# A change to a kernel

A Trainium2 kernel in raw Bass. Each change is traced through the code before it is run; then its result is given, and at the end why.

## The inputs

The reference program's inputs, by name, type and shape:

~~~text
x: float32 [8, 512, 512]
ctx_1024: float32 [8, 120, 512]
g_xattn: float32 [1]
g_ffn: float32 [1]
L0_xattn_Wq: float32 [512, 512]
L0_xattn_bq: float32 [512]
L0_xattn_Wk: float32 [512, 512]
L0_xattn_bk: float32 [512]
L0_xattn_Wv: float32 [512, 512]
L0_xattn_bv: float32 [512]
L0_xattn_We: float32 [8, 512, 512]
L0_xattn_be: float32 [8, 512]
L0_xattn_Wo: float32 [512, 512]
L0_xattn_bo: float32 [512]
L0_ffn_w_gate: float32 [512, 8]
L0_ffn_w_expert: float32 [512, 512]
L0_ffn_b_expert: float32 [512]
~~~

## The kernel

This version passes the check below. Parts that the changes do not touch are left out, as marked.

~~~python
from contextlib import ExitStack
import concourse.bass as bass
from concourse import mybir
F32 = mybir.dt.float32
F32R = mybir.dt.float32r
F16 = mybir.dt.float16
BF16 = mybir.dt.bfloat16
U32 = mybir.dt.uint32
ALU = mybir.AluOpType
ACT = mybir.ActivationFunctionType
AX = mybir.AxisListType
P = 128
B, S, D = 8, 512, 512
SK = 120
H, DK = 16, 32
NE = 8
CAP = 100
NT = S // P
NK = D // P
# ... lines 20 to 25 stand in the diff
STACK = 3 * DK + 1
ROW_GROUPS = ((0, 1), (2, 3, 4), (5, 6, 7))
ACT_STACKS = ((2, 0), (2, 1))
STACK_DMAS = 3 * HJ - len(ACT_STACKS)
FAR = 1.0e6
def build(nc, x, ctx, g_xattn, g_ffn, Wq, bq, Wk, bk, Wv, bv, We, be, Wo, bo, w_gate, w_expert, b_expert, out):
    assert x.shape == (B, S, D) and ctx.shape == (B, SK, D) and H * DK == D
    x_rows = x.rearrange("b (t p) d -> b p t d", p=P)
    out_rows = out.rearrange("b (t p) d -> b p t d", p=P)
    out_flat = out.rearrange("b s d -> (b s) d")
    k_scratch = nc.dram_tensor("k_scratch", (B, 3 * DK, HJ, NK * SK), F16, kind="Internal").ap()
    with ExitStack() as st:
        def sb(name, shape, dt):
            return st.enter_context(nc.sbuf_tensor(name, shape, dt))
# ... lines 40 to 50 stand in the diff
        ident = sb("ident", [P, P], F32)
        tri = sb("tri", [P, P], BF16)
        ones_bf = sb("ones_bf", [P, P], BF16)
        den_sel = sb("den_sel", [SK, NK, DK], F32)
        head_sel = sb("head_sel", [P, NK, P], F32R)
        gate_sum = sb("gate_sum", [P, NE], F32)
# ... lines 57 to 60 left out
        tanh_g = sb("tanh_g", [P, 2], F32)
        mix_scale = sb("mix_scale", [P, 1], F32)
        neg_half = sb("neg_half", [P, NT], F32)
        t_half = sb("t_half", [CAP, NE], F32)
        ones_col = sb("ones_col", [P, 1], F32)
        place_iota = sb("place_iota", [P, CAP], F32)
        token_iota = sb("token_iota", [P, NT], F32)
        rank8 = sb("rank8", [P, NT, NE], F32)
        table = sb("table", [CAP, 2, NE], F32)
# ... lines 70 to 74 left out
        with ExitStack() as pro:
            def pb(name, shape, dt):
                return pro.enter_context(nc.sbuf_tensor(name, shape, dt))
            raw = [pb(f"raw{i}", [P, NK, D], F32) for i in range(3)]
            w_sum = pb("w_sum", [P, NK, D], F32)
            woT = pb("woT", [P, NK, D], F32)
            be_sb = pb("be_sb", [NE, D], F32)
            bo_bc = pb("bo_bc", [P, D], F32)
# ... lines 83 to 108 stand in the diff
        neg_max = sb("neg_max", [P, NT, NK, HJ], F32)
        shift = sb("shift", [H, S], F16)
        l_max = sb("l_max", [P, NT], F32)
        l_sub = sb("l_sub", [P, NT, NE], F32)
        l_exp = sb("l_exp", [P, NT, NE], F32)
        ranked = sb("ranked", [P, NT, NE], F32)
# ... lines 115 to 117 left out
        gate = sb("gate", [P, NT], F32)
        place_all = sb("place_all", [P, NT, NE], F32)
        place = sb("place", [P, NT], F32)
        place_hot = sb("place_hot", [P, NT, CAP], F32)
        token = sb("token", [P, NT], F32)
        entry = sb("entry", [P, NT, 2, NE], F32)
# ... lines 124 to 132 stand in the diff
        t_rstd = sb("t_rstd", [CAP, NE], F32)
        ps = st.enter_context(nc.psum_tensor("ps", [P, 8, 512], F32))
        quad = ps[:, 0:4, :]
        num_b, den_b, g0_b, g1_b = (ps[:, i, :] for i in range(4, 8))
        pair_b = (g1_b, g0_b)
        s_const = sem("s_const")
# ... lines 139 to 141 left out
        s_setv = sem("s_setv")
        s_tanh = sem("s_tanh")
        s_wt = {n: [sem(f"s_{n}{i}") for i in range(NK)] for n in ("wkT", "wvT", "wqT", "woT")}
# ... lines 145 to 151 left out
        s_x = [sem(f"s_xload{i}") for i in range(NX)]
# ... lines 153 to 159 left out
        s_xlo = sem("s_xlo")
# ... lines 161 to 183 left out
        s_mix = sem("s_mix")
        s_xbias = sem("s_xbias")
        s_x1 = sem("s_x1")
# ... lines 187 to 194 left out
        s_lp = sem("s_lp")
# ... lines 196 to 201 left out
        s_pl = sem("s_pl")
        s_plr = sem("s_plr")
        s_en = sem("s_en")
        s_tb = sem("s_tb")
        s_tab = sem("s_tab")
        s_tail = sem("s_tail")
# ... lines 208 to 213 stand in the diff
        s_tbn = sem("s_tbn")
        s_tmv = sem("s_tmv")
        s_tve = sem("s_tve")
        s_trs = sem("s_trs")
        s_txn = sem("s_txn")
        s_tt = sem("s_tt")
# ... lines 220 to 226 left out
        s_x2l = sem("s_x2l")
        s_lm = sem("s_lm")
        s_lc = sem("s_lc")
# ... lines 230 to 234 left out
        def unit(name, pe, needs=(), act=None, dve=None):
# ... lines 236 to 239 left out
            if late:
                bank = (4, 5, 5, 4, 7)[i - late[0]]
                before = next(u["done"] for u in reversed(units) if u["bank_no"] == bank)
            else:
                bank, before = i % 8, units[i - 8]["done"] if i >= 8 else []
            units.append(dict(pe=pe, needs=list(needs), free=before, bank=ps[:, bank, :], bank_no=bank,
                              act=act, dve=dve, done=done))
            made[name] = done
        def needs_of(*names):
            return [w for n in names for w in made[n]]
        def copy_evac(i, dst, view):
            if i % 2 == 0:
                return dict(act=lambda e, b: e.activation(dst, view(b), ACT.Copy))
            return dict(dve=lambda e, b: e.tensor_copy(dst, view(b)))
# ... lines 254 to 260 stand in the diff
                    ins = e.transpose(b[0:rows, i * cols:(i + 1) * cols], src_of(i), ident[0:cols, 0:cols])
                return ins
            return pe
        consts = [(s_set, 2)]
        unit("bias", turn(lambda i: bias_rows[:, :], 1, 2 * NK, P), consts + [(s_bqk, 16 * 2)],
             dve=lambda e, b: e.tensor_scalar(bias_cols[:, :], b[:, 0:2 * NK], QK_SCALE, None, ALU.mult))
        slots = [r_[:, :, :] for r_ in raw] + [xb[:, 2, :, :], xb[:, 3, :, :]]
        slot_of = {"wkT": 0, "wvT": 1, "wqT": 2, "woT": 3, "we0": 4,
# ... lines 269 to 272 left out
        def ctx_unit(b_):
            unit(("ctxT", b_), turn(lambda i: ctx_raw[:, b_, i * P:(i + 1) * P], NK, SK, P),
                 consts + [(s_ctx[b_], 16)],
                 **pair_evac(ctxT_hi[:, :, b_ * SK:(b_ + 1) * SK], ctxT_lo[:, :, b_ * SK:(b_ + 1) * SK],
                             lambda b: b[:, 0:NK * SK].rearrange("p (k s) -> p k s", k=NK), 1.0))
        def weight_units(name, whole=None, pair=None, scale=1.0):
            for i in range(NK):
                pe = turn(lambda k, i=i: slots[slot_of[name]][:, i, k * P:(k + 1) * P], NK, P, P)
                cols = slice(i * P, (i + 1) * P)
                view = lambda b: b.rearrange("p (k s) -> p k s", k=NK)
                if pair is None:
                    evac = copy_evac(i, whole[:, :, cols], view)
                else:
                    evac = pair_evac(pair[0][:, :, cols], pair[1][:, :, cols], view, scale)
                unit((name, i), pe, consts + [(s_wt[name][i], 16)], **evac)
        def products3(e, out_, a, b):
            steps = [(k, pa, pb_) for k in range(NK) for pa, pb_ in ((0, 0), (0, 1), (1, 0))]
            for i, (k, pa, pb_) in enumerate(steps):
                ins = e.matmul(out_, a(pa, k), b(pb_, k), start=(i == 0), stop=(i == len(steps) - 1))
            return ins
        def k_units(half):
            lo_b, hi_b = half * HALF, (half + 1) * HALF
            for g in range(NK):
                def pe(e, b, g=g):
                    return products3(e, b[:, 0:HALF * SK],
                                     lambda p, k: (wkT_hi, wkT_lo)[p][:, k, g * P:(g + 1) * P],
                                     lambda p, k: (ctxT_hi, ctxT_lo)[p][:, k, lo_b * SK:hi_b * SK])
                unit(("k", half, g), pe,
                     needs_of(*[("wkT", k) for k in range(NK)], *[("ctxT", b_) for b_ in range(lo_b, hi_b)], "bias"),
                     act=lambda e, b, g=g: e.activation(
                         k_hi[:, lo_b:hi_b, g, :], b[:, 0:HALF * SK].rearrange("p (b s) -> p b s", s=SK),
                         ACT.Identity, bias=bias_cols[:, NK + g:NK + g + 1]),
                     dve=lambda e, b, g=g: e.scalar_tensor_tensor(
                         out=k_lo[:, lo_b:hi_b, g, :], in0=b[:, 0:HALF * SK].rearrange("p (b s) -> p b s", s=SK),
                         scalar=bias_cols[:, NK + g:NK + g + 1], in1=k_hi[:, lo_b:hi_b, g, :],
                         op0=ALU.add, op1=ALU.subtract))
        def v_unit(b_):
            def pe(e, b):
                return products3(e, b[0:SK, :], lambda p, k: (ctxT_hi, ctxT_lo)[p][:, k, b_ * SK:(b_ + 1) * SK],
# ... lines 312 to 318 stand in the diff
                    ins = e.matmul(b[:, k:k + 1], be_sb[:, k * P:(k + 1) * P], ones_col[0:NE, :],
                                   start=True, stop=True)
                return ins
            unit("be_col", col, [(s_const, 16 * N_CONST), (s_set, 4)],
                 dve=lambda e, b: e.tensor_scalar(be_col[:, :], b[:, 0:NK], 1.0 / NE, None, ALU.mult))
        def mix_units():
            def row(e, b):
                for k in range(NK):
                    ins = e.matmul(b[:, :], be_col[:, k:k + 1].to_broadcast([P, P]), woT[:, k, :],
                                   start=(k == 0), stop=(k == NK - 1))
                return ins
            unit("mix_bias", row, needs_of("be_col", *[("woT", k) for k in range(NK)]) + [(s_const, 16 * N_CONST)],
                 dve=lambda e, b: e.tensor_tensor(mix_bias[:, :], b[:, :], bo_bc[:, :], ALU.add))
            for k in range(NK):
                def pe(e, b, k=k):
                    for o in range(NK):
                        ins = e.matmul(b[:, :], w_sum[:, o, k * P:(k + 1) * P], woT[:, o, :],
                                       start=(o == 0), stop=(o == NK - 1))
                    return ins
                unit(("mix", k), pe, needs_of(*[("woT", o) for o in range(NK)]) + [(s_ws, NE - 1)]
# ... lines 339 to 345 stand in the diff
            ctx_unit(b_)
# ... lines 347 to 353 stand in the diff
        be_unit()
        for b_ in range(B):
            v_unit(b_)
        N_FIRST = len(units)
        FIRST_ACT = sum(u["act"] is not None for u in units)
        FIRST_DVE = sum(u["dve"] is not None for u in units)
# ... lines 360 to 364 left out
        last_turn = {n: 1 + max(i for i, u in enumerate(units) if u["done"] == made[(n, NK - 1)])
                     for n in ("wkT", "wvT", "wqT", "woT")}
# ... lines 367 to 375 left out
        def ok(b):
            return 0 <= b < B
        def run(over, order):
            for r in over:
                for step, ahead, arg in order:
                    if ok(r + ahead):
                        step(r + ahead, arg)
        tail_uses = [("row", 0), ("row", 1), ("row", 2), ("x2", 0), ("x2", 1), ("x2", 2), ("x2", 3), ("logits", 0),
                     ("row", 3), ("row", 4), ("row", 5), ("row", 6), ("row", 7)]
        def tail_bank(kind, i):
            return pair_b[tail_uses.index((kind, i)) % 2]
        def tail_bank_free(e, kind, i):
            n = tail_uses.index((kind, i))
            if n < 2:
                e.wait_ge(s_x1, 4 * (B - 1) + 3 + n)
                return
            kind, i = tail_uses[n - 2]
            if kind == "row":
                e.wait_ge(s_thi, i + 1)
                e.wait_ge(s_tlo, i + 1)
            elif kind == "x2":
                e.wait_ge(s_x2e, 4 * (B - 1) + i + 1)
                e.wait_ge(s_x2h, i + 1)
                e.wait_ge(s_x2l, i + 1)
            else:
                e.wait_ge(s_lpe, B)
        def places_bank(b):
            return pair_b[0] if b == B - 3 else den_b
        def table_bank(b):
            return pair_b[1] if b == B - 4 else pair_b[0] if b == B - 3 else num_b
        def x_bank(t):
            return pair_b[(0, 0, 1, 0)[t]]
        def x2_bank(b, t):
            return pair_b[(t + 1) % 2] if b < B - 1 else tail_bank("x2", t)
# ... lines 410 to 413 left out
        def _(e):
# ... lines 415 to 424 left out
            for b_ in range(B):
                load(ctx_raw[:, b_, :], ctx[b_], s_ctx[b_])
            load(gates[:, 0:1], g_xattn.partition_broadcast(P), s_gates)
            load(gates[:, 1:2], g_ffn.partition_broadcast(P), s_gates)
            load_tiles("wvT", Wv)
            load_tiles("wqT", Wq)
            load(bv_bc[:, :], bv.partition_broadcast(SK), s_const)
            load(bo_bc[:, :], bo.partition_broadcast(P), s_const)
            load(be_sb[:, :], be, s_const)
            e.wait_ge(s_setv, 1)
# ... lines 435 to 437 left out
            load(xb[:, 0, :, :], x_rows[0], s_x[0])
            for ex in range(NE):
# ... lines 440 to 449 left out
                if ex == 2:
                    load(xb[:, 1, :, :], x_rows[1], s_x[1])
            e.wait_ge(s_ws, 5)
            load(xb[:, 2, :, :], x_rows[2], s_x[2])
            first_units_over(e)
            e.wait_ge(s_setv, SETV - 1)
            for r in range(-1, B):
                if ok(r + 1):
# ... lines 458 to 461 left out
                    for j in range(HJ):
                        load(k_diag[j * DK:(j + 1) * DK, :, j * SK:(j + 1) * SK],
                             k_scratch[r + 1, 0:DK, j, :].rearrange("d (g s) -> d g s", g=NK), s_kd)
                if 1 <= r < B:
                    e.wait_ge(s_x1, 4 * r)
                    load(out_rows[r - 1], xb[:, (r - 1) % NX, :, :], s_st)
                if 0 <= r <= B - 3:
                    if ok(r - 1):
                        e.wait_ge(s_st, 16 * r)
                        e.wait_ge(s_x2n, 4 * r)
                    if ok(r + 3):
                        load(xb[:, (r + 3) % NX, :, :], x_rows[r + 3], s_x[(r + 3) % NX])
                    else:
                        load(xb[:, (r + 3) % NX, :, :], w_expert.rearrange("(k p) n -> p k n", p=P), s_we)
                if ok(r + 1):
# ... lines 477 to 491 left out
            for t in range(NT):
                e.wait_ge(s_lo, t + 1)
                load(out_rows[B - 1][:, t, :], xb[:, (B - 1) % NX, t, :], s_ls)
# ... lines 495 to 497 left out
        def _(e):
            def mm(out_, a, b, start=True, stop=True, **kw):
                return e.matmul(out_, a, b, start=start, stop=stop, **kw)
            def prepare(_, i):
# ... lines 502 to 504 left out
                u["pe"](e, u["bank"]).then_inc(s_pt, 1)
# ... lines 506 to 508 left out
            def parts3(bank, a_hi, a_lo, b_hi, b_lo, hi_wait=None, lo_wait=None, steps_of=slice(None)):
                steps = [(a_hi(k), b(k), hi_wait, k) for k in range(NK) for b in (b_hi, b_lo)]
                steps += [(a_lo(k), b_hi(k), lo_wait, k) for k in range(NK)]
                for i, (a, b, wait, k) in list(enumerate(steps))[steps_of]:
                    if wait:
                        e.wait_ge(wait[0], wait[1] + k + 1)
                    ins = mm(bank, a, b, start=(i == 0), stop=(i == len(steps) - 1))
                return ins
            def x_turn(b, t):
# ... lines 518 to 520 left out
                if t in (0, 2):
                    if ok(b - 2):
                        e.wait_ge(s_x1, 4 * (b - 2) + 3 + t // 2)
                    elif ok(b - 1):
# ... lines 525 to 528 left out
                if t % 2:
                    e.wait_ge(s_xhi, 4 * b + (t + 1) // 2)
                    e.wait_ge(s_xlo, 4 * b + (t + 1) // 2)
                for k in range(NK):
                    ins = e.transpose(x_bank(t)[:, k * P:(k + 1) * P], xn[:, t, k * P:(k + 1) * P], ident[:, :])
                ins.then_inc(s_xt, 1)
            def scores(b, g):
                if g == 0:
                    e.wait_ge(s_setv, SETV)
# ... lines 538 to 545 left out
                for j in range(HJ):
                    ins = mm(quad[0:SK, j, :], k_stack[0:STACK, b % 2, j, g * SK:(g + 1) * SK],
                             q_stack[0:STACK, j, g, :])
                ins.then_inc(s_sc, 1)
            def values(b, g):
# ... lines 551 to 558 left out
                for j in range(HJ):
                    row = slice(j * DK, (j + 1) * DK)
                    col = g * P + j * DK
                    mm(num_b[row, :], v_all[:, b, col:col + DK], probs[:, g % 2, j, :])
                for j in range(HJ):
                    row = slice(j * DK, (j + 1) * DK)
                    ins = mm(den_b[row, :], den_sel[:, g, :], probs[:, g % 2, j, :], start=(g == 0), stop=(g == NK - 1))
                ins.then_inc(s_val, 1)
            def x2_turn(b, t):
# ... lines 568 to 573 left out
                elif t < 2:
                    if ok(b + 2):
                        e.wait_ge(s_xhi, 4 * (b + 2) + t + 3)
                        e.wait_ge(s_xlo, 4 * (b + 2) + t + 3)
                else:
                    e.wait_ge(s_x2e, 4 * b + t - 1)
                for k in range(NK):
                    ins = e.transpose(x2_bank(b, t)[:, k * P:(k + 1) * P], xn[:, t, k * P:(k + 1) * P], ident[:, :])
                ins.then_inc(s_x2t, 1)
            def partial_logits(b, _):
# ... lines 584 to 586 left out
                for k in range(NK):
                    ins = mm(part_bank(b)[k * DK:(k + 1) * DK, :], wg[:, k, :], x2nT[:, k, :])
                ins.then_inc(s_lp, 1)
            def logits(b, _):
                e.wait_ge(s_lpe, b + 1)
                if ok(b + 1):
# ... lines 593 to 596 left out
                for t in range(NT):
                    ins = mm(num_b[:, t * NE:(t + 1) * NE], partT[:, t * P:(t + 1) * P], gate_sum[:, :])
                ins.then_inc(s_lg, 1)
            def q_tile(b, g):
                if g == 0:
                    e.wait_ge(s_xhi, 4 * b + 4)
                    e.wait_ge(s_xlo, 4 * b + 4)
                    if ok(b - 2):
                        e.wait_ge(s_x2e, 4 * (b - 2) + 4)
                elif g == 1:
                    if ok(b - 2):
# ... lines 608 to 612 left out
                parts3(pair_b[g % 2], lambda k: wqT_hi[:, k, col], lambda k: wqT_lo[:, k, col],
                       lambda k: xnT_hi[:, k, :], lambda k: xnT_lo[:, k, :]).then_inc(s_q, 1)
            def max_scores(b, g):
# ... lines 616 to 621 left out
                for t in range(NT):
                    ins = mm(quad[:, t, 0:HJ * SK], q_hi[:, g, t * P:(t + 1) * P], k_diag[:, g, :])
                ins.then_inc(s_ms, 1)
            def spread_rden(b, g):
                bank = (den_b, num_b)[g % 2]
                e.wait_ge(s_rhi, b + 1)
                e.wait_ge(s_rlo, b + 1)
                if g < 2:
                    e.wait_ge(s_num, 4 * b + 4)
                    if ok(b - 1):
# ... lines 632 to 634 left out
                mm(bank, head_sel[:, g, :], rden_hi[:, :], stop=False)
                mm(bank, head_sel[:, g, :], rden_lo[:, :], start=False).then_inc(s_bc, 1)
            def mix_steps(b, t, steps_of):
                tok = slice(t * P, (t + 1) * P)
                return parts3(pair_b[t % 2], lambda k: attn_hi[:, k, tok], lambda k: attn_lo[:, k, tok],
                              lambda k: mixT_hi[:, k, :], lambda k: mixT_lo[:, k, :],
                              (s_ahi, 4 * b), (s_alo, 4 * b), steps_of)
            def mix_high(b, t):
                if t < 2:
                    if ok(b + 1):
# ... lines 645 to 650 left out
                else:
                    e.wait_ge(s_x1, 4 * b + t - 1)
                mix_steps(b, t, slice(0, 2 * NK))
            def mix_low(b, t):
                mix_steps(b, t, slice(2 * NK, 3 * NK)).then_inc(s_mix, 1)
            def max_turn(b, _):
                e.wait_ge(s_mx, 4 * b + 4)
                if ok(b - 1):
# ... lines 659 to 662 left out
                if ok(b - 3):
                    e.wait_ge(s_plr, b - 2)
                for t in range(NT):
                    ins = e.transpose(den_b[0:H, t * P:(t + 1) * P], neg_max[:, t, :, :], ident[:, :])
                ins.then_inc(s_mt, 1)
            def places(b, _):
                e.wait_ge(s_ch, b + 1)
                e.wait_ge(s_plr, b)
                if b == B - 3:
                    e.wait_ge(s_x1, 4 * (B - 1))
# ... lines 673 to 675 left out
                bank = places_bank(b)[:, 0:NT * NE]
                mm(bank, tri[:, :], ch, stop=False)
                mm(bank, ones_bf[:, :], base_cnt[:, b % 2, :, :].rearrange("p t e -> p (t e)"),
                   start=False).then_inc(s_pl, 1)
            def table_rows(b, _):
# ... lines 681 to 684 left out
                elif b == B - 4:
                    e.wait_ge(s_x1, 4 * (B - 1))
# ... lines 687 to 691 left out
                for t in range(NT):
                    ins = mm(table_bank(b)[0:CAP, 0:2 * NE], place_hot[:, t, :],
                             entry[:, t, :, :].rearrange("p w e -> p (w e)"), start=(t == 0), stop=(t == NT - 1))
                ins.then_inc(s_tb, 1)
            def late_unit(i):
                return prepare, 1, N_FIRST + i
            run([-1], [
# ... lines 699 to 703 left out
            run(range(0, B - 1), [
# ... lines 705 to 714 left out
            run([B - 1], [
# ... lines 716 to 725 left out
            def row_turn(_, x_):
                e.wait_ge(s_txn, x_ + 1)
                tail_bank_free(e, "row", x_)
                for k in range(NK):
                    ins = e.transpose(tail_bank("row", x_)[:, k * P:k * P + CAP], row_n[:, x_ % 4, k * P:(k + 1) * P],
                                      ident[0:CAP, 0:CAP])
                ins.then_inc(s_tt, 1)
            def row_product(_, x_):
# ... lines 734 to 737 left out
                tok = slice((x_ % 4) * P, (x_ % 4) * P + CAP)
                parts3(quad[0:CAP, x_ % 4, :], lambda k: xnT_hi[:, k, tok], lambda k: xnT_lo[:, k, tok],
                       lambda k: wqT_hi[:, k, :], lambda k: wqT_lo[:, k, :]).then_inc(s_tmm, 1)
            def last_product(_, t):
                e.wait_ge(s_x2h, t + 1)
                e.wait_ge(s_x2l, t + 1)
                e.wait_ge(s_to, t + 5)
                tok = slice(t * P, (t + 1) * P)
                parts3(quad[:, t, :], lambda k: attn_hi[:, k, tok], lambda k: mixT_lo[:, k, tok],
                       lambda k: wqT_hi[:, k, :], lambda k: wqT_lo[:, k, :]).then_inc(s_lm, 1)
            run([B - 1], [
# ... lines 749 to 756 left out
        def _(e):
            def act(out_, in_, func=ACT.Copy, **kw):
                return e.activation(out_, in_, func, **kw)
# ... lines 760 to 768 left out
            def prepare(_, i):
                u = units[i]
                if u["act"] is not None:
                    e.wait_ge(s_pt, i + 1)
                    u["act"](e, u["bank"]).then_inc(s_pa, 1)
            for i in range(N_FIRST):
                prepare(0, i)
                for half in range(2):
                    if i >= 4 and units[i - 4]["done"] == made[("k", half, NK - 1)]:
                        store_k(half)
# ... lines 779 to 785 stand in the diff
                e.wait_ge(s_xt, 4 * b + t + 1)
                e.wait_ge(s_q, 4 * b)
                act(xnT_hi[:, :, t * P:(t + 1) * P], x_bank(t).rearrange("p (k s) -> p k s", k=NK)).then_inc(s_xhi, 1)
            def rden_high(b, _):
                e.wait_ge(s_rec, b + 1)
                e.wait_ge(s_bc, 4 * b)
                act(rden_hi[:, :], rden[:, :]).then_inc(s_rhi, 1)
            def shift_row(b, _):
                e.wait_ge(s_mt, b + 1)
                e.wait_ge(s_rsh, 16 * b)
                act(shift[:, :], den_b[0:H, :], scale=1.0 / SHIFT_UNIT).then_inc(s_sh, 1)
            def attn_high(b, g):
                e.wait_ge(s_at, 4 * b + g + 1)
                e.wait_ge(s_mix, 4 * b)
                act(attn_hi[:, g, :], attn[:, g, :]).then_inc(s_ahi, 1)
            def exp(b, g):
# ... lines 802 to 805 left out
                act(probs[:, g % 2, :, :], quad[0:SK, :, :], ACT.Exp,
                    scale=1.0 / (QK_SCALE * QK_SCALE * float(DK) ** 0.5)).then_inc(s_ex, 1)
            def q_high(b, g):
# ... lines 809 to 811 left out
                act(q_hi[:, g, :], pair_b[g % 2], ACT.Identity, bias=bias_cols[:, g:g + 1]).then_inc(s_qhi, 1)
# ... lines 813 to 816 left out
                act(q_stack[part * DK:(part + 1) * DK, j, :, :],
                    q_hi[j * DK:(j + 1) * DK, :, :]).then_inc(s_rsk, 1)
            def value_out(b, g):
                e.wait_ge(s_val, 4 * b + g + 1)
                e.wait_ge(s_ahi, 4 * b)
                e.wait_ge(s_alo, 4 * b)
                act(attn[:, g, :], num_b).then_inc(s_num, 1)
            def x2_out(b, t):
                e.wait_ge(s_x2t, 4 * b + t + 1)
                e.wait_ge(s_mix, 4 * b + 4)
                act(x2nT[:, :, t * P:(t + 1) * P], x2_bank(b, t).rearrange("p (k s) -> p k s", k=NK)).then_inc(s_x2e, 1)
            def part_out(b, _):
                e.wait_ge(s_lp, b + 1)
                e.wait_ge(s_lg, b)
                act(partT[:, :], part_bank(b)).then_inc(s_lpe, 1)
            def gate_exp(b, _):
                e.wait_ge(s_lsub, b + 1)
# ... lines 834 to 840 stand in the diff
                e.wait_ge(s_tt, x_ + 1)
                if x_ >= 4:
                    e.wait_ge(s_tmm, x_ - 3)
                act(xnT_hi[:, :, (x_ % 4) * P:(x_ % 4) * P + CAP],
                    tail_bank("row", x_).rearrange("p (k s) -> p k s", k=NK)[:, :, 0:CAP]).then_inc(s_thi, 1)
            def x2_high(b, t):
                e.wait_ge(s_x2t, 4 * b + t + 1)
                e.wait_ge(s_mix, 4 * B)
                act(attn_hi[:, :, t * P:(t + 1) * P],
                    tail_bank("x2", t).rearrange("p (k s) -> p k s", k=NK)).then_inc(s_x2h, 1)
            late_unit = lambda i: (prepare, 1, N_FIRST + i)
            run([-1], [
# ... lines 853 to 856 left out
            run(range(0, B - 1), [
# ... lines 858 to 865 left out
            run([B - 1], [
# ... lines 867 to 872 left out
                (part_out, 0, 0), (row_high, 0, 3), (row_high, 0, 4), (gate_exp, 0, 0),
                (row_high, 0, 5), (row_high, 0, 6), (row_high, 0, 7),
            ])
        @block.vector
        def _(e):
            e.memset(wg[:, :, :], 0.0).then_inc(s_setv, 1)
# ... lines 879 to 885 stand in the diff
                              ident[:, g::DK].unsqueeze(2).to_broadcast([P, HJ, DK])).then_inc(s_setv, 1)
            e.tensor_reduce(gate_sum[:, :], ident[:, :].rearrange("p (k c) -> p c k", k=NK)[:, 0:NE, :],
                            AX.X, ALU.add).then_inc(s_setv, 1)
            def stats1(b, t):
                e.wait_ge(s_x[b % NX], 16 * (b // NX + 1))
                if b:
                    e.wait_ge(s_mv1, 4 * b)
                e.bn_stats(bn_raw[:, 0, t, :], xb[:, b % NX, t, :]).then_inc(s_bn1, 1)
# ... lines 894 to 897 left out
            def prepare(_, i):
                u = units[i]
                if u["dve"] is not None:
# ... lines 901 to 903 left out
                    u["dve"](e, u["bank"]).then_inc(s_pv, 1)
            def normalise1(b, t):
                e.wait_ge(s_rs1, b + 1)
                e.wait_ge(s_mv1, 4 * b + 4)
                if ok(b - 3):
                    e.wait_ge(s_x2t, 4 * (b - 3) + t + 1)
                if ok(b - 1):
                    e.wait_ge(s_xt, 4 * (b - 1) + t + 1)
                e.tensor_scalar(xn[:, t, :], xb[:, b % NX, t, :], mv[:, b % 2, t, 0:1], rstd[:, b % 2, t:t + 1],
                                ALU.subtract, ALU.mult).then_inc(s_xn, 1)
            for i in range(N_FIRST):
# ... lines 915 to 919 left out
                if units[i]["done"] == made[("v", 5)]:
                    e.wait_ge(s_pt, CTX_TURNED)
                    e.memset(k_diag[:, :, :], 0.0).then_inc(s_setv, 1)
# ... lines 923 to 925 left out
            def scale_bias(_, __):
                e.wait_ge(s_tanh, 2)
                e.wait_ge(*made["mix_bias"][0])
                e.tensor_scalar(mix_bias[:, :], mix_bias[:, :], tanh_g[:, 0:1], None, ALU.mult).then_inc(s_setv, 1)
            def x_lo(b, t):
# ... lines 931 to 937 stand in the diff
                e.wait_ge(s_rlo, b)
                e.reciprocal(rden[:, :], den_b).then_inc(s_rec, 1)
            def rden_low(b, _):
                e.wait_ge(s_rhi, b + 1)
                e.wait_ge(s_rec, b + 1)
                e.tensor_tensor(rden_lo[:, :], rden[:, :], rden_hi[:, :].bitcast(F32), ALU.subtract).then_inc(s_rlo, 1)
            def divide(b, g):
                e.wait_ge(s_bc, 4 * b + g + 1)
                e.tensor_tensor(attn[:, g, :], (den_b, num_b)[g % 2], attn[:, g, :], ALU.mult).then_inc(s_at, 1)
            def x1_tile(b, t):
# ... lines 948 to 954 stand in the diff
                e.bn_stats(bn_raw[:, 1, t, :], xb[:, b % NX, t, :]).then_inc(s_bn2, 1)
            def moments2(b, _):
                e.wait_ge(s_x2n, 4 * b)
                for t in range(NT):
                    e.wait_ge(s_bn2, 4 * b + t + 1)
                    e.bn_aggr(mv[:, 2, t, :], bn_raw[:, 1, t, :]).then_inc(s_mv2, 1)
            def normalise2(b, t):
                e.wait_ge(s_rs2, b + 1)
                e.wait_ge(s_mv2, 4 * b + 4)
                if ok(b - 1):
                    e.wait_ge(s_x2t, 4 * (b - 1) + t + 1)
                e.wait_ge(s_xt, 4 * min(b + 2, B - 1) + t + 1)
                e.tensor_scalar(xn[:, t, :], xb[:, b % NX, t, :], mv[:, 2, t, 0:1], rstd[:, 2, t:t + 1],
                                ALU.subtract, ALU.mult).then_inc(s_x2n, 1)
            def q_low(b, g):
                e.wait_ge(s_qhi, 4 * b + g + 1)
                e.scalar_tensor_tensor(out=q_lo[:, g, :], in0=pair_b[g % 2], scalar=bias_cols[:, g:g + 1],
                                       in1=q_hi[:, g, :], op0=ALU.add, op1=ALU.subtract).then_inc(s_qlo, 1)
            def maxima(b, g):
                e.wait_ge(s_ms, 4 * b + g + 1)
                e.wait_ge(s_mt, b)
                e.tensor_reduce(neg_max[:, :, g, :], quad[:, :, 0:HJ * SK].rearrange("p t (j s) -> p t j s", j=HJ),
                                AX.X, ALU.max, negate=True).then_inc(s_mx, 1)
            steps = [0]
            def link(ins):
                steps[0] += 1
                ins.then_inc(s_g, 1)
# ... lines 982 to 984 left out
            def logit_gap(b, _):
# ... lines 986 to 988 left out
                e.tensor_tensor(l_sub[:, :, :], lg, wide(l_max[:, :]), ALU.subtract).then_inc(s_lsub, 1)
            def choose(b, _):
                e.wait_ge(s_lsub, b + 1)
                flat = "p t e -> p (t e)"
                link(e.scalar_tensor_tensor(out=ranked[:, :, :].rearrange(flat), in0=l_sub[:, :, :].rearrange(flat),
                                            scalar=0.0, in1=rank8[:, :, :].rearrange(flat),
                                            op0=ALU.is_equal, op1=ALU.mult))
                link(e.tensor_reduce(top_rank[:, :], ranked[:, :, :], AX.X, ALU.max))
                link(e.tensor_tensor(choice[:, :, :], ranked[:, :, :], wide(top_rank[:, :]), ALU.is_equal))
                for t in range(NT):
                    nxt = base_cnt[:, b % 2, t + 1, :] if t + 1 < NT else base_cnt[:, (b + 1) % 2, 0, :]
                    link(e.tensor_tensor(nxt, base_cnt[:, b % 2, t, :], choice[:, t, :], ALU.add))
                e.wait_ge(s_lexp, b + 1)
                link(e.tensor_reduce(l_sum[:, :], l_exp[:, :, :], AX.X, ALU.add))
                e.reciprocal(gate[:, :], l_sum[:, :]).then_inc(s_ch, 1)
            def read_places(b, _):
# ... lines 1005 to 1007 left out
                e.tensor_tensor(place_all[:, :, :], pl, choice[:, :, :], ALU.mult).then_inc(s_plr, 1)
                e.wait_ge(s_plr, b + 1)
                link(e.tensor_reduce(place[:, :], place_all[:, :, :], AX.X, ALU.add))
            def enter(b, _):
# ... lines 1012 to 1015 left out
                link(e.tensor_scalar(token[:, :], token_iota[:, :], float(b * S), None, ALU.add))
                e.tensor_tensor(entry[:, :, 0, :], choice[:, :, :], wide(token[:, :]), ALU.mult)
                e.tensor_tensor(entry[:, :, 1, :], choice[:, :, :], wide(gate[:, :]), ALU.mult).then_inc(s_en, 1)
            def add_table(b, _):
# ... lines 1020 to 1022 left out
                tab = table[:, :, :].rearrange(flat)
                e.tensor_tensor(tab, table_bank(b)[0:CAP, 0:2 * NE], tab, ALU.add).then_inc(s_tab, 1)
            late_unit = lambda i: (prepare, 1, N_FIRST + i)
            run([-1], [
# ... lines 1027 to 1032 left out
            run(range(0, B - 1), [
# ... lines 1034 to 1041 left out
                (stats2, 0, 0), (stats2, 0, 1), (x1_tile, 0, 2), (normalise1, 2, 0),
                (normalise1, 2, 1), (normalise1, 2, 2), (x_lo, 2, 0), (x1_tile, 0, 3), (normalise1, 2, 3),
            ])
            def row_index(_, __):
                e.wait_ge(s_tab, B - 1)
                link(e.tensor_scalar(far[:, :], table[:, 0, :], 0.0, FAR, ALU.is_equal, ALU.mult))
# ... lines 1048 to 1053 stand in the diff
                    e.bn_stats(t_bn[:, x_, :], rows[:, x_, :]).then_inc(s_tbn, 1)
                for x_ in ROW_GROUPS[n]:
                    e.wait_ge(s_tbn, x_ + 1)
                    e.bn_aggr(t_mv[:, x_, :], t_bn[:, x_, :]).then_inc(s_tmv, 1)
            def row_norm(_, x_):
                n = 1 + [x_ in group for group in ROW_GROUPS].index(True)
# ... lines 1060 to 1062 left out
                    e.wait_ge(s_tt, x_ - 3)
                e.tensor_scalar(row_n[:, x_ % 4, :], rows[:, x_, :], t_mv[:, x_, 0:1], t_rstd[:, x_:x_ + 1],
                                ALU.subtract, ALU.mult).then_inc(s_txn, 1)
            def row_lo(_, x_):
                e.wait_ge(s_thi, x_ + 1)
                if x_ >= 4:
# ... lines 1069 to 1075 stand in the diff
                e.wait_ge(s_row, 2)
                e.wait_ge(s_tail, 16)
                e.scalar_tensor_tensor(out=rows[:, x_, :], in0=rden[0:CAP, :], scalar=coef[:, x_:x_ + 1],
                                       in1=rows[:, x_, :], op0=ALU.mult, op1=ALU.add).then_inc(s_tb1, 1)
# ... lines 1080 to 1098 stand in the diff
                e.wait_ge(s_x2n, 4 * b + t + 1)
                row = xb[:, b % NX, t, :]
                e.scalar_tensor_tensor(out=row, in0=rden[:, :], scalar=last_coef[:, t:t + 1], in1=row,
                                       op0=ALU.mult, op1=ALU.add).then_inc(s_lb, 1)
# ... lines 1103 to 1110 stand in the diff
                (normalise2, -1, 1), (choose, -2, 0), (normalise2, -1, 2), (normalise2, -1, 3),
                (add_table, -3, 0), (read_places, -2, 0), (enter, -2, 0),
                (reciprocal, 0, 0), (add_table, -2, 0), (rden_low, 0, 0), (logit_gap, -1, 0), (divide, 0, 0),
                (divide, 0, 1), (divide, 0, 2), (divide, 0, 3), (choose, -1, 0), (x1_tile, 0, 0),
                (read_places, -1, 0), (enter, -1, 0), (x1_tile, 0, 1), (add_table, -1, 0), (row_index, 0, 0),
# ... lines 1116 to 1130 left out
        def _(e):
            n = [0]
            def made_const(ins):
                n[0] += 1
                ins.then_inc(s_set, 1)
# ... lines 1136 to 1146 left out
            made_const(e.iota(place_iota[:, :], pattern=[[1, CAP]], base=1, channel_multiplier=0,
# ... lines 1148 to 1152 left out
            made_const(e.memset(table[:, :, :], 0.0))
# ... lines 1154 to 1156 left out
            def rsqrt(done_mv, s_ve, s_rs, mean_var, tmp, dst, half_c):
                e.tensor_scalar(tmp, mean_var, EPS, None, ALU.add).then_inc(s_ve, 1)
                e.wait_ge(s_ve, done_mv)
                e.tensor_tensor(dst, tmp, half_c, ALU.pow).then_inc(s_rs, 1)
            def rstd1(b, _):
# ... lines 1162 to 1165 left out
            def rstd2(b, _):
# ... lines 1167 to 1169 left out
            def sum_we(ex):
# ... lines 1171 to 1177 left out
                e.tensor_tensor(w_sum[:, :, :], first, slots[slot_of[f"we{ex}"]], ALU.add).then_inc(s_ws, 1)
            for ex in range(1, NE):
                sum_we(ex)
                if ex == 4:
                    rstd1(0, 0)
            first_units_over(e)
            e.wait_ge(s_ws, NE - 1)
            for i in range(2):
                made_const(e.memset(k_stack[3 * DK:STACK, i, :, :], SHIFT_UNIT))
                e.wait_ge(s_set, n[0])
            def attn_low(b, g):
                e.wait_ge(s_ahi, 4 * b + g + 1)
# ... lines 1190 to 1196 stand in the diff
                e.wait_ge(s_xn, 4 * b + 4)
                for t in range(NT):
# ... lines 1199 to 1214 stand in the diff
            e.wait_ge(s_row, 1)
            def gather(x_):
                e.indirect_dma_start(
                    out=rows[:, x_, :], out_offset=None, in_=out_flat[0:(B - 1) * S, :],
                    in_offset=bass.IndirectOffsetOnAxis(ap=row_ix[:, x_:x_ + 1], axis=0),
                    bounds_check=(B - 1) * S - 1, oob_is_err=False).then_inc(s_ga[x_], 16)
# ... lines 1221 to 1228 left out
            rstd2(B - 1, 0)
# ... lines 1230 to 1233 left out
            for x_ in range(NE):
                e.wait_ge(s_to, x_ + 1)
                e.indirect_dma_start(
                    out=out_flat[0:(B - 1) * S, :],
                    out_offset=bass.IndirectOffsetOnAxis(ap=row_ix[:, x_:x_ + 1], axis=0),
                    in_=rows[:, x_, :], in_offset=None,
                    bounds_check=(B - 1) * S - 1, oob_is_err=False).then_inc(s_sca, 16)
# ... lines 1241 to 1244 left out
def kernel(**inputs):
# ... lines 1246 to 1255 left out
    out = nc.dram_tensor("out_0_dram", (B, S, D), F32, kind="ExternalOutput").ap()
# ... lines 1257 to 1259 left out
~~~

## The check

Each version is built for the chip and then run in the instruction-level simulator with its race detector on. The run must end, and the outputs must be finite and agree with the reference within bounds. A version can fail by a data race, a semaphore race, a deadlock, NaN or inf, wrong values, a read of memory that it has not written, or a refusal by the build. The simulator fills memory that was never written with NaN and refuses most reads of bytes that still belong to an earlier tile.

## Change 1, to the kernel above

~~~diff
--- before.py
+++ after.py
@@ -20,6 +20,10 @@
 HJ = P // DK
 HALF = B // 2
 QK_SCALE = 16.0
+V_SCALE = 16.0
+ATTN_SCALE = 4.0
+MIX_SCALE = 64.0
+FFN_SCALE = 64.0
 SHIFT_UNIT = 1024.0
 EPS = 1e-5
 NX = 4
@@ -40,11 +44,11 @@
         def sem(name):
             return st.enter_context(nc.semaphore(name))
         xb = sb("xb", [P, NX, NT, D], F32)
-        wqT_hi = sb("wqT_hi", [P, NK, D], F32R)
-        wqT_lo = sb("wqT_lo", [P, NK, D], F32R)
-        mixT_hi = sb("mixT_hi", [P, NK, D], F32R)
-        mixT_lo = sb("mixT_lo", [P, NK, D], F32R)
-        with nc.sbuf_tensor("wkT_hi", [P, NK, D], F32R) as wkT_hi, nc.sbuf_tensor("wkT_lo", [P, NK, D], F32R) as wkT_lo:
+        wqT_hi = sb("wqT_hi", [P, NK, D], F16)
+        wqT_lo = sb("wqT_lo", [P, NK, D], F16)
+        mixT_hi = sb("mixT_hi", [P, NK, D], F16)
+        mixT_lo = sb("mixT_lo", [P, NK, D], F16)
+        with nc.sbuf_tensor("wkT_hi", [P, NK, D], F16) as wkT_hi, nc.sbuf_tensor("wkT_lo", [P, NK, D], F16) as wkT_lo:
             pass
         v_all = sb("v_all", [SK, B, D], F32)
         mix_bias = sb("mix_bias", [P, D], F32)
@@ -83,26 +87,26 @@
             be_col = pb("be_col", [P, NK], F32)
         probs = sb("probs", [SK, 2, HJ, S], F32)
         attn = sb("attn", [P, NK, S], F32)
-        attn_hi = sb("attn_hi", [P, NK, S], F32R)
+        attn_hi = sb("attn_hi", [P, NK, S], F16)
         with nc.sbuf_tensor("x2nT", [P, NK, S], F32) as x2nT:
             pass
-        attn_lo = sb("attn_lo", [P, NK, S], F32R)
+        attn_lo = sb("attn_lo", [P, NK, S], F16)
         rden = sb("rden", [P, S], F32)
         rden_hi = sb("rden_hi", [P, S], F32R)
         rden_lo = sb("rden_lo", [P, S], F32R)
         partT = sb("partT", [P, S], F32)
         with ExitStack() as pro:
             ctx_raw = pb("ctx_raw", [SK, B, D], F32)
-            ctxT_hi = pb("ctxT_hi", [P, NK, B * SK], F32R)
-            ctxT_lo = pb("ctxT_lo", [P, NK, B * SK], F32R)
+            ctxT_hi = pb("ctxT_hi", [P, NK, B * SK], F16)
+            ctxT_lo = pb("ctxT_lo", [P, NK, B * SK], F16)
             k_hi = pb("k_hi", [P, B, NK, SK], F16)
             k_lo = pb("k_lo", [P, B, NK, SK], F16)
             bv_bc = pb("bv_bc", [SK, D], F32)
         xn = sb("xn", [P, NT, D], F32)
         k_diag = sb("k_diag", [P, NK, HJ * SK], F16)
         k_stack = sb("k_stack", [P, 2, HJ, NK * SK], F16)
-        xnT_hi = sb("xnT_hi", [P, NK, S], F32R)
-        xnT_lo = sb("xnT_lo", [P, NK, S], F32R)
+        xnT_hi = sb("xnT_hi", [P, NK, S], F16)
+        xnT_lo = sb("xnT_lo", [P, NK, S], F16)
         q_hi = sb("q_hi", [P, NK, S], F16)
         q_lo = sb("q_lo", [P, NK, S], F16)
         q_stack = sb("q_stack", [P, HJ, NK, S], F16)
@@ -124,9 +128,11 @@
         rows = probs[0:CAP, :, :, :].rearrange("p a j s -> p (a j) s")
         row_n = xb[0:CAP, (B - 3) % NX, :, :]
         last_coef = sb("last_coef", [P, NT], F32)
+        last_coef_y = sb("last_coef_y", [P, NT], F32)
         far = sb("far", [CAP, NE], F32)
         row_ix = sb("row_ix", [CAP, NE], U32)
         coef = sb("coef", [CAP, NE], F32)
+        coef_y = sb("coef_y", [CAP, NE], F32)
         t_bn = sb("t_bn", [CAP, NE, 6], F32)
         t_mv = sb("t_mv", [CAP, NE, 2], F32)
         t_ve = sb("t_ve", [CAP, NE], F32)
@@ -208,6 +214,7 @@
         s_row = sem("s_row")
         s_clr = sem("s_clr")
         s_we = sem("s_we")
+        s_wsc = sem("s_wsc")
         s_wehi = sem("s_wehi")
         s_welo = sem("s_welo")
         s_ga = [sem(f"s_ga{e}") for e in range(NE)]
@@ -254,7 +261,7 @@
         def pair_evac(hi, lo, view, scale):
             return dict(act=lambda e, b: e.activation(hi, view(b), ACT.Copy, scale=scale),
                         dve=lambda e, b: e.scalar_tensor_tensor(out=lo, in0=view(b), scalar=scale,
-                                                                in1=hi.bitcast(F32), op0=ALU.mult, op1=ALU.subtract))
+                                                                in1=hi, op0=ALU.mult, op1=ALU.subtract))
         def turn(src_of, n, cols, rows):
             def pe(e, b):
                 for i in range(n):
@@ -312,7 +319,8 @@
                                  lambda p, k: (mixT_hi, mixT_lo)[p][:, k, :])
             unit(("v", b_), pe,
                  needs_of(*[("wvT", k) for k in range(NK)], ("ctxT", b_)) + [(s_const, 16 * N_CONST)],
-                 dve=lambda e, b: e.tensor_tensor(v_all[:, b_, :], b[0:SK, :], bv_bc[:, :], ALU.add))
+                 dve=lambda e, b: e.scalar_tensor_tensor(out=v_all[:, b_, :], in0=b[0:SK, :], scalar=1.0 / V_SCALE,
+                                                          in1=bv_bc[:, :], op0=ALU.mult, op1=ALU.add))
         def be_unit():
             def col(e, b):
                 for k in range(NK):
@@ -339,7 +347,7 @@
                      + ([(s_qhi, 3), (s_qlo, 3)] if k == NK - 1 else []),
                      act=lambda e, b, k=k: e.activation(mixT_hi[:, k, :], b, ACT.Copy, scale=mix_scale[:, 0:1]),
                      dve=lambda e, b, k=k: e.scalar_tensor_tensor(
-                         out=mixT_lo[:, k, :], in0=b, scalar=mix_scale[:, 0:1], in1=mixT_hi[:, k, :].bitcast(F32),
+                         out=mixT_lo[:, k, :], in0=b, scalar=mix_scale[:, 0:1], in1=mixT_hi[:, k, :],
                          op0=ALU.mult, op1=ALU.subtract))
         weight_units("wkT", pair=(wkT_hi, wkT_lo), scale=QK_SCALE)
         for b_ in range(HALF):
@@ -347,7 +355,7 @@
         k_units(0)
         for b_ in range(HALF, B):
             ctx_unit(b_)
-        weight_units("wvT", pair=(mixT_hi, mixT_lo))
+        weight_units("wvT", pair=(mixT_hi, mixT_lo), scale=V_SCALE)
         k_units(1)
         weight_units("wqT", pair=(wqT_hi, wqT_lo), scale=QK_SCALE)
         weight_units("woT", whole=woT)
@@ -779,7 +787,7 @@
             e.wait_ge(s_gates, 16 * 2)
             act(tanh_g[:, :], gates[:, :], ACT.Tanh).then_inc(s_tanh, 1)
             e.wait_ge(s_tanh, 1)
-            act(mix_scale[:, :], tanh_g[:, 0:1], scale=1.0 / NE).then_inc(s_tanh, 1)
+            act(mix_scale[:, :], tanh_g[:, 0:1], scale=MIX_SCALE / NE).then_inc(s_tanh, 1)
             e.wait_ge(s_tanh, 2)
             first_units_over(e)
             def x_hi(b, t):
@@ -834,7 +842,7 @@
                 act(l_exp[:, :, :], l_sub[:, :, :], ACT.Exp).then_inc(s_lexp, 1)
             def expert_high(b, _):
                 if b == B - 1:
-                    e.wait_ge(s_we, 16)
+                    e.wait_ge(s_wsc, 1)
                     e.wait_ge(s_q, 4 * B)
                     act(wqT_hi[:, :, :], xb[:, B % NX, :, :]).then_inc(s_wehi, 1)
             def row_high(_, x_):
@@ -879,7 +887,7 @@
             e.memset(den_sel[:, :, :], 0.0).then_inc(s_setv, 1)
             e.wait_ge(s_setv, 2)
             for g in range(NK):
-                e.memset(den_sel[:, g, g::NK], 1.0).then_inc(s_setv, 1)
+                e.memset(den_sel[:, g, g::NK], 1.0 / ATTN_SCALE).then_inc(s_setv, 1)
             e.wait_ge(s_set, 2)
             for g in range(NK):
                 e.tensor_copy(head_sel[:, g, :].rearrange("p (j d) -> p j d", d=DK),
@@ -931,7 +939,7 @@
                 e.wait_ge(s_xhi, 4 * b + t + 1)
                 tok = slice(t * P, (t + 1) * P)
                 e.tensor_tensor(xnT_lo[:, :, tok], x_bank(t).rearrange("p (k s) -> p k s", k=NK),
-                                xnT_hi[:, :, tok].bitcast(F32), ALU.subtract).then_inc(s_xlo, 1)
+                                xnT_hi[:, :, tok], ALU.subtract).then_inc(s_xlo, 1)
             def reciprocal(b, _):
                 e.wait_ge(s_val, 4 * b + 4)
                 e.wait_ge(s_rhi, b)
@@ -948,7 +956,8 @@
                 e.wait_ge(s_mix, 4 * b + t + 1)
                 e.wait_ge(s_xbias, b + 1)
                 row = xb[:, b % NX, t, :]
-                e.tensor_tensor(row, pair_b[t % 2], row, ALU.add).then_inc(s_x1, 1)
+                e.scalar_tensor_tensor(out=row, in0=pair_b[t % 2], scalar=1.0 / (ATTN_SCALE * MIX_SCALE), in1=row,
+                                       op0=ALU.mult, op1=ALU.add).then_inc(s_x1, 1)
             def stats2(b, t):
                 e.wait_ge(s_x1, 4 * b + t + 1)
                 e.wait_ge(s_mv2, 4 * b)
@@ -1048,6 +1057,8 @@
                 e.scalar_tensor_tensor(out=row_ix[:, :], in0=far[:, :], scalar=-1.0, in1=table[:, 0, :],
                                        op0=ALU.add, op1=ALU.add).then_inc(s_row, 1)
                 e.tensor_scalar(coef[:, :], table[:, 1, :], tanh_g[0:CAP, 1:2], None, ALU.mult).then_inc(s_row, 1)
+                e.tensor_scalar(coef_y[:, :], table[:, 1, :], tanh_g[0:CAP, 1:2], 1.0 / FFN_SCALE,
+                                ALU.mult, ALU.mult).then_inc(s_row, 1)
             def row_stats(_, n):
                 for x_ in ROW_GROUPS[n]:
                     e.wait_ge(s_ga[x_], 16)
@@ -1069,7 +1080,7 @@
                     e.wait_ge(s_tmm, x_ - 3)
                 tok = slice((x_ % 4) * P, (x_ % 4) * P + CAP)
                 bank = tail_bank("row", x_).rearrange("p (k s) -> p k s", k=NK)[:, :, 0:CAP]
-                e.tensor_tensor(xnT_lo[:, :, tok], bank, xnT_hi[:, :, tok].bitcast(F32),
+                e.tensor_tensor(xnT_lo[:, :, tok], bank, xnT_hi[:, :, tok],
                                 ALU.subtract).then_inc(s_tlo, 1)
             def row_base(_, x_):
                 e.wait_ge(s_txn, x_ + 1)
@@ -1080,19 +1091,22 @@
             def row_out(_, x_):
                 e.wait_ge(s_tmm, x_ + 1)
                 e.wait_ge(s_tb1, x_ + 1)
-                e.scalar_tensor_tensor(out=rows[:, x_, :], in0=quad[0:CAP, x_ % 4, :], scalar=coef[:, x_:x_ + 1],
+                e.wait_ge(s_row, 3)
+                e.scalar_tensor_tensor(out=rows[:, x_, :], in0=quad[0:CAP, x_ % 4, :], scalar=coef_y[:, x_:x_ + 1],
                                        in1=rows[:, x_, :], op0=ALU.mult, op1=ALU.add).then_inc(s_to, 1)
             def x2_lo(_, t):
                 e.wait_ge(s_x2h, t + 1)
                 tok = slice(t * P, (t + 1) * P)
                 e.tensor_tensor(mixT_lo[:, :, tok], tail_bank("x2", t).rearrange("p (k s) -> p k s", k=NK),
-                                attn_hi[:, :, tok].bitcast(F32), ALU.subtract).then_inc(s_x2l, 1)
+                                attn_hi[:, :, tok], ALU.subtract).then_inc(s_x2l, 1)
             def last_coefs(b, _):
                 e.wait_ge(s_ch, b + 1)
                 e.scalar_tensor_tensor(out=last_coef[:, :], in0=place[:, :], scalar=CAP + 0.5, in1=gate[:, :],
                                        op0=ALU.is_lt, op1=ALU.mult).then_inc(s_lc, 1)
                 e.wait_ge(s_lc, 1)
                 e.tensor_scalar(last_coef[:, :], last_coef[:, :], tanh_g[:, 1:2], None, ALU.mult).then_inc(s_lc, 1)
+                e.wait_ge(s_lc, 2)
+                e.tensor_scalar(last_coef_y[:, :], last_coef[:, :], 1.0 / FFN_SCALE, None, ALU.mult).then_inc(s_lc, 1)
             def last_base(b, t):
                 e.wait_ge(s_lc, 2)
                 e.wait_ge(s_tail, 16)
@@ -1103,8 +1117,9 @@
             def last_out(b, t):
                 e.wait_ge(s_lm, t + 1)
                 e.wait_ge(s_lb, t + 1)
+                e.wait_ge(s_lc, 3)
                 row = xb[:, b % NX, t, :]
-                e.scalar_tensor_tensor(out=row, in0=quad[:, t, :], scalar=last_coef[:, t:t + 1], in1=row,
+                e.scalar_tensor_tensor(out=row, in0=quad[:, t, :], scalar=last_coef_y[:, t:t + 1], in1=row,
                                        op0=ALU.mult, op1=ALU.add).then_inc(s_lo, 1)
             run([B - 1], [
                 (stats2, -1, 2), (stats2, -1, 3), (moments2, -1, 0), (enter, -3, 0), (normalise2, -1, 0),
@@ -1190,7 +1205,7 @@
                 e.wait_ge(s_mix, 4 * b)
                 if ok(b - 1):
                     e.wait_ge(s_lp, b)
-                e.tensor_tensor(attn_lo[:, g, :], attn[:, g, :], attn_hi[:, g, :].bitcast(F32),
+                e.tensor_tensor(attn_lo[:, g, :], attn[:, g, :], attn_hi[:, g, :],
                                 ALU.subtract).then_inc(s_alo, 1)
             def add_bias(b, _):
                 e.wait_ge(s_setv, SETV)
@@ -1199,16 +1214,24 @@
                     row = xb[:, b % NX, t, :]
                     ins = e.tensor_tensor(row, row, mix_bias[:, :], ALU.add)
                 ins.then_inc(s_xbias, 1)
+            def expert_scale(b, _):
+                if b == B - 1:
+                    e.wait_ge(s_we, 16)
+                    for k in range(NK):
+                        row = xb[:, B % NX, k, :]
+                        ins = e.tensor_scalar(row, row, FFN_SCALE, None, ALU.mult)
+                    ins.then_inc(s_wsc, 1)
             def expert_low(b, _):
+                e.wait_ge(s_wsc, 1)
                 e.wait_ge(s_wehi, 1)
                 for k in range(NK):
-                    e.tensor_tensor(wqT_lo[:, k, :], xb[:, B % NX, k, :], wqT_hi[:, k, :].bitcast(F32),
+                    e.tensor_tensor(wqT_lo[:, k, :], xb[:, B % NX, k, :], wqT_hi[:, k, :],
                                     ALU.subtract).then_inc(s_welo, 1)
             def clear_rows(b, _):
                 e.wait_ge(s_val, 4 * B)
                 e.memset(rows[:, :, :], 0.0).then_inc(s_clr, 1)
             attn_lows = [(attn_low, 0, g) for g in range(NK)]
-            run(range(-1, B - 1), [(rstd2, -1, 0), (add_bias, 0, 0), (rstd1, 2, 0)] + attn_lows)
+            run(range(-1, B - 1), [(rstd2, -1, 0), (add_bias, 0, 0), (rstd1, 2, 0)] + attn_lows + [(expert_scale, 1, 0)])
             run([B - 1], [(rstd2, -1, 0), (add_bias, 0, 0), (expert_low, 0, 0), (clear_rows, 0, 0)] + attn_lows)
             e.wait_ge(s_clr, 1)
             e.wait_ge(s_st, 16 * (B - 1))
~~~

### Trace

1. Hunks in the diff's order.
   - New constants: V_SCALE, ATTN_SCALE, MIX_SCALE, FFN_SCALE.
   - `wqT`, `mixT` and `wkT` hi/lo go from F32R to F16.
   - `attn_hi`, `attn_lo`, `ctxT_hi`, `ctxT_lo`, `xnT_hi` and `xnT_lo` go to F16.
   - New tensors `last_coef_y` and `coef_y`; new semaphore `s_wsc`.
   - `pair_evac` and the other low parts drop `.bitcast(F32)`.
   - The v evacuation divides by V_SCALE; the wvT units scale by it.
   - `mix_scale` gets MIX_SCALE, and `den_sel` holds 1/4.
   - `x1_tile` rescales its bank by 1/256.
   - `row_index` adds a third `s_row`, `last_coefs` a third `s_lc`; `row_out` and `last_out` wait for them.
   - GpSimd gains `expert_scale`; `expert_high` and `expert_low` wait on `s_wsc`.

2. Scale algebra. The v weights are multiplied by 16 and the sum by 1/16. `den_sel` of 0.25 makes `den_b` a quarter, so `rden` and `attn` are four times larger. `mixT` is 64 times larger. `x1_tile` multiplies by 1/(4·64), which matches. The bias arrives through `add_bias`, outside that product. The expert weights are multiplied by 64, and `coef_y` and `last_coef_y` carry 1/64; `row_base` still uses unscaled `coef`. The algebra agrees.

3. Operand rules. Is an F32 PSUM input beside an F16 SBUF input legal on VectorE? Each low-part instruction on VectorE that the diff changes has one PSUM input and writes SBUF, as `k_lo` already does with F16. GpSimd's `attn_low` and `expert_scale` touch only SBUF. In `parts3` and `products3` both matmul operands are now F16. `rden_hi` and `head_sel` stay F32R together. Nothing is refused here.

4. New waits. `expert_scale` has b = r+1, so it acts only at r = 6, b = 7, after `attn_low(6)`. It waits `s_we` 16. The sync engine loads `w_expert` when r+3 = 8, at r = 5, after `s_st` 80 and `s_x2n` 20, neither of which comes from this GpSimd work. `s_wsc` reaches 1 on the last of four multiplies. Each Q7 core handles its own 16 partitions, and a wait on completion precedes `expert_low`. In `last_coefs`, `s_lc` 2 is awaited before the third write, and `last_out` waits 3. In `row_index` the third increment follows the first two, and `row_out` waits 3. These close.

5. Addresses. The kernel reuses space by closing scopes: the first `pro` closes after `be_col`, then `probs` starts at the same base. Take that base as 0, in bytes per partition.
   - `raw` three times 8192: 0 to 24576.
   - `w_sum`: 24576 to 32768.
   - `woT`: 32768 to 40960.
   - `be_sb`: 40960 to 43008.
   - `bo_bc`: 43008 to 45056.
   - `be_col`: from 45056, 16 bytes.
   The listing from `raw` to `be_col` has no gap, nor has the list from `probs` to `ctx_raw`.

6. The second list before the change: `probs` to 16384, `attn` to 24576, `attn_hi` to 32768, `attn_lo` (over `x2nT`) to 40960, `rden` to 43008, `rden_hi` to 45056, `rden_lo` to 47104, `partT` to 49152. `ctx_raw` then began at 49152, beyond `be_col`. The context tensors and the prologue weights, alive at the same time, were disjoint.

7. The second list after it: `attn_hi` 24576 to 28672, `attn_lo` 28672 to 32768, `rden` to 34816, `rden_hi` to 36864, `rden_lo` to 38912, `partT` to 40960. `ctx_raw` now begins at 40960, with 2048 bytes per batch. So `ctx_raw[:, 0, :]` is 40960 to 43008, exactly `be_sb`; `ctx_raw[:, 1, :]` is 43008 to 45056, exactly `bo_bc`; and `be_col` lies in batch 2. Partitions overlap too: `ctx_raw` has 0..119, `be_sb` 0..7, `bo_bc` 0..127.

8. Does anything order these? On the sync queue, `load(ctx_raw[:, b_, :], ctx[b_], s_ctx[b_])` runs for eight batches. Then follow the gates, `load_tiles("wvT", Wv)`, `load_tiles("wqT", Wq)`, `load(bv_bc[:, :], ...)`, `load(bo_bc[:, :], ...)` and `load(be_sb[:, :], be, s_const)`. The first wait printed in that stretch, `e.wait_ge(s_setv, 1)`, comes after `be_sb`. The helpers' bodies are left out. `s_setv` 1 is in any case only the memset of `wg`. The Trainium skill's DMA page says that two DMAs through the same engine are not ordered in their writes and that only the completion semaphore orders them. So the write of batch 1 and the write of `bo_bc` hit the same bytes unordered.

9. The reader side. `ctx_unit(1)` transposes `ctx_raw[:, 1, ...]` on TensorE after `s_ctx[1]` 16. The `bo_bc` load waits for no TensorE completion in the printed lines, so it can write while or before the transpose reads. If it lands first, the context of batch 1 becomes a bias row, and of batch 0 partly `be`. If context lands last, `be_unit` reads context as `be`. Whichever way, there are also wrong values behind the race.

10. Second overlap: `x2nT` is still F32, 8192 bytes, now 28672 to 36864. It covers `attn_lo`, `rden` (its k = 2) and `rden_hi` (its k = 3). The old pairing was with `attn_lo` alone, guarded by `s_lp` in `attn_low`. `reciprocal(b)` waits `s_val`, `s_rhi` and `s_rlo`, with no `s_lp`; whether TensorE's order saves it stands in left-out run lists. In the tail, `rden` is read by `row_base` and `last_base` after `s_tail`, while `x2_out(B-1)` writes those bytes. That load's own waits are left out. This is suspicious but not needed for the verdict.

11. `wkT` shrinks to 8192 bytes under `v_all`'s 16384, so it lies under batches 0 to 3. `v_all` is written after v products that TensorE issues after the k products, and MATMULs complete in program order. That one closes.

12. Weighing. The arithmetic, dtypes and new semaphores hold up. The shrinking of `attn_hi` and `attn_lo` moves `ctx_raw` down by 8192 bytes onto `be_sb`, `bo_bc` and `be_col`, which are live together, and the prologue's DMAs write both sides without an order. That is met in the first loads on every schedule, ahead of the `x2nT` overlap and of the wrong numbers it would cause. The forecast is a data race.

Verdict before the run: it fails with a data race (chance of passing: 4 in 100).

### Result

The version failed with a data race.

~~~text
RaceCondition: Single-core race (core 0)
WRITE(bo_bc) without proper synchronization with prior op READ(ctx_raw) which is PE instruction #22, but this WRITE is only synchronized with PE instructions through #0. The current op is SDMA packets on HWDGE queue of SP (qSPDynamicHW) engines 0,1,2,3,4,5,6,7,8,9,10,11,12,13,14,15 (#25 on engine 0).
Prior Instruction I-368 :  PE Matmult wait:S[s_ctx1]>=16 out=[dt.float32@ps_set+3072:[[4096, 128], [1, 120]]] in=[dt.float32@ident_set:[[128, 120], [1, 120]], dt.float32@ctx_raw_set+512:[[4096, 120], [1, 128]]] start_tensor_calc=True stop_tensor_calc=True is_transpose=True tile_size=(128, 128) tile_position=(0, 0) 
Current Instruction I-77 :  SP DMACopy out=[dt.float32@bo_bc_set:[[512, 128], [1, 512]]] in=[dt.float32@in_L0_xattn_bo_dram_set:[[0, 128], [1, 512]]] queue=qSPDynamicHW mode=Copy oob_is_err=True cce_op=AluOpType.bypass single_packet=False ant_dge_precooked=True  update:S[s_const]+=16
~~~

## Trying a fix

Steps 7 to 9 found it: the WRITE(bo_bc) by SP's I-77 hits `ctx_raw` batch 1, which TensorE's I-368 reads after `s_ctx1` 16. Padding must restore the old bases; the same shrinkage exposes `rden` to `x2nT` (step 10) and slides `k_hi` under `q_hi` and `q_lo`.

~~~diff
--- before.py
+++ after.py
@@ -92,4 +92,5 @@
             pass
         attn_lo = sb("attn_lo", [P, NK, S], F16)
+        attn_pad = sb("attn_pad", [P, NK, S], F32)
         rden = sb("rden", [P, S], F32)
         rden_hi = sb("rden_hi", [P, S], F32R)
@@ -100,4 +101,5 @@
             ctxT_hi = pb("ctxT_hi", [P, NK, B * SK], F16)
             ctxT_lo = pb("ctxT_lo", [P, NK, B * SK], F16)
+            ctxT_pad = pb("ctxT_pad", [P, NK, B * SK], F32)
             k_hi = pb("k_hi", [P, B, NK, SK], F16)
             k_lo = pb("k_lo", [P, B, NK, SK], F16)
@@ -108,4 +110,5 @@
         xnT_hi = sb("xnT_hi", [P, NK, S], F16)
         xnT_lo = sb("xnT_lo", [P, NK, S], F16)
+        xnT_pad = sb("xnT_pad", [P, NK, S], F32)
         q_hi = sb("q_hi", [P, NK, S], F16)
         q_lo = sb("q_lo", [P, NK, S], F16)
~~~

Relative to the `probs` base, `rden` returns to 40960 and `ctx_raw` to 49152, past `be_col`; `x2nT` covers only `attn_lo` and padding. The other pads restore `k_hi` and `q_hi`. Space stays below the passing kernel's: `wqT` and `mixT` still save 16384 bytes per partition, against 48 for the two new coefficients. What remains is a hidden fault in left-out waits, such as those for `attn_lo` over `w_sum`, or a precision loss. Chance of passing: 84 in 100.

The patched version passed the check.

The run confirms that the three pads remove the reported race, with no new wait or fault; it was not run on a chip. The patch cures the fault. It gives up space that F16 freed in this region: 8192, 15360 and 8192 bytes per partition of padding. "Padding must restore the old bases" is too strong: any layout that keeps live bytes apart would do, and so would waits that order the accesses to the shared bytes. The need of the `ctxT_pad` and `xnT_pad` hunks is not proven.

## Why change 1 failed

The rule the code sets is that closing a buffer's scope frees its bytes, so `probs` starts where `raw0` did while the prologue weights are still in use. Before the change only the sizes of the buffers ahead of `ctx_raw` kept it beyond `be_col`; no wait did. The race matters on a chip too: the Trainium skill's architecture page calls unsynchronised concurrent access to the same memory a real hazard. No run here shows corrupted values.

The trace in hindsight. The forecast was right. Steps 5 to 9 decided it. Step 9 is the pair the message names; the two DMA writes of step 8, which step 12 repeats as the fault, are not named. Step 9's "Whichever way, there are also wrong values" does not follow from its two cases: the transposes may also read the context before the bias rows land.

Step 12's "the prologue's DMAs write both sides" is false for `be_col`. VectorE writes `be_col` after the products of `be_unit`, which TensorE issues after all the context transposes, so that overlap is ordered.

Step 10 rested on left-out run lists. Its bytes are right: `x2nT` at 28672 to 36864 covered `attn_lo`, `rden` and `rden_hi`. No run shows a failure there, and in the patched version `x2nT` covers only `attn_lo` and part of `attn_pad`.

To carry over. When a change alters the size of buffers in a scope-based layout, by dtype or by shape, add up again the start of every later buffer that reuses freed bytes. Then check what is still live or still being loaded there, and whether a wait orders the two.
